# A change to a kernel

A Trainium2 kernel in raw Bass. Each change is traced through the code before it is run; then its result is given, and at the end why.

## The inputs

The reference program's inputs, by name, type and shape:

~~~text
x: float32 [4, 512, 512]
fside_BxS2xS2_0: float32 [4, 512, 512]
ctx_1024: float32 [4, 512, 256]
L0_attn_w_qa: float32 [512, 384]
L0_attn_q_norm_w: float32 [384]
L0_attn_w_qb: float32 [384, 3072]
L0_attn_w_kva: float32 [512, 192]
L0_attn_kv_norm_w: float32 [128]
L0_attn_w_kvb: float32 [128, 4096]
L0_attn_w_o: float32 [2048, 512]
L0_ffn_router_w: float32 [8, 512]
L0_ffn_w1: float32 [8, 512, 128]
L0_ffn_w2: float32 [8, 128, 512]
L0_ffn_w3: float32 [8, 512, 128]
~~~

## The kernel

This version passes the check below. Parts that the changes do not touch are left out, as marked.

~~~python
import concourse.bass as bass
from concourse import mybir
from contextlib import ExitStack
import math
B, L, D = 4, 512, 512
P = 128
TB = L // P
NT = B * TB
DC = D // P
H, DN, DR, DV = 16, 128, 64, 128
QL, KVL = 384, 128
QC = QL // P
AW = QL + KVL + DR
NPAIR = B * H // 2
GH = 8
E, FF = 8, 128
INNER = 256
# ... lines 18 to 20 left out
def decoder_layer(nc, x, fside, ctxw, w_qa, q_norm_w, w_qb, w_kva, kv_norm_w, w_kvb, w_o,
# ... lines 22 to 26 left out
    def sem(name):
        return es.enter_context(nc.semaphore(name))
    def at(t, off, n):
        return t[:, off:off + n]
    x1_dram = nc.dram_tensor("x_after_attention", (B, L, D), fp32, kind="Internal").ap()
    with es:
        ident16 = es.enter_context(nc.sbuf_tensor("ident16", [P, P], fp16))
        identb = es.enter_context(nc.sbuf_tensor("identb", [P, P], bf16))
        identf = es.enter_context(nc.sbuf_tensor("identf", [P, P], fp32))
        maskb = es.enter_context(nc.sbuf_tensor("maskb", [P, P], bf16))
        scal = es.enter_context(nc.sbuf_tensor("scal", [P, 40], fp32))
        banks = [es.enter_context(nc.psum_tensor(f"bank{i}", [P, 512], fp32)) for i in range(8)]
# ... lines 39 to 54 left out
        place = [0]
        def take(cols, dt=fp32):
            words = cols if dt in (fp32, u32) else (cols + 1) // 2
            a = arena[:, place[0]:place[0] + words]
            place[0] += words
            assert place[0] <= ARENA, place
            return a if dt == fp32 else a.bitcast(dt)
        WA = take(2 * DC * AW, fp16)
        WQ = take(2 * QC * H * DN, fp16)
        WR = take(2 * QC * H * DR, fp16)
        early_free = place[0]
# ... lines 66 to 68 left out
        fixed = place[0]
        OT = take(2 * 2 * GH * L, fp16)
        odd_at = place[0]
        CT_N, CN_N, KR_N = 2 * (QC + 1) * L, 2 * TB * KVL, 3 * L
        ODD_AT = 2 * place[0]
# ... lines 74 to 77 left out
        XA_AT = place[0]
# ... lines 79 to 82 left out
        prepared = place[0]
        EVEN_AT = 2 * place[0]
# ... lines 85 to 88 left out
        QR_AT = place[0]
        QR = take(2 * 3 * L, fp16)
        ROPEF = arena[:, QR_AT:QR_AT + 2 * TB * 2 * DR]
        XN_AT = place[0]
# ... lines 93 to 96 left out
        CH_AT = place[0]
# ... lines 98 to 110 left out
        place[0] = fixed
# ... lines 112 to 114 left out
        assert place[0] <= XA_AT
        place[0] = XA_AT + TB * D
        SA = take(DC * AW)
# ... lines 118 to 120 left out
        assert place[0] <= prepared
# ... lines 122 to 196 left out
        def walk(pair):
            for i in range(NPAIR):
                n = i // 2 + TB
                pair(i, i & 1, first=(i == 0), last=(i == NPAIR - 1),
                     prep=(n, (n >> 2) & 1, n & 3) if n < NT else None,
                     ahead=n + 1 if i & 1 and n + 1 < NT else None)
        def started(q):
            return not (isinstance(q, int) and q < 0)
        place[0] = 0
        WF = [take(TB * D) for _ in range(2)]
        XB = [take(TB * D) for _ in range(2)]
        NX = [take(TB * D)]
        WSB = [take(D) for _ in range(2)]
        sm = [take(100) for _ in range(2)]
        assert place[0] <= early_free
        place[0] = early_free
        WC = [take(TB * INNER) for _ in range(2)]
        W1S, W3S = take(E * D), take(E * D)
        W1B, W3B, W2B = (take(E * D, bf16) for _ in range(3))
        assert place[0] <= odd_at
        place[0] = odd_at
        QX = [take(TB * D, bf16) for _ in range(2)]
        QXT = [take(DC * L, bf16) for _ in range(2)]
        QWT = [take(DC * L, bf16) for _ in range(2)]
        assert place[0] <= XA_AT
        place[0] = XA_AT + TB * D
        SG = [take(TB * INNER) for _ in range(2)]
        AG = [take(TB * INNER) for _ in range(2)]
        assert place[0] <= prepared
        place[0] = prepared
        moe = place[0]
        NX.append(take(TB * D))
        HF = [take(TB * D) for _ in range(2)]
        assert place[0] <= XN_AT
        place[0] = XN_AT
        XB += [take(TB * D), XA]
        assert place[0] <= CH_AT
        place[0] = CH_AT
        RWN = take(D)
        RT = take(DC * E)
        AMT = [t[:, 0:32] for t in sm]
        AM = [t[:, 32:40] for t in sm]
        SS, RS = [t[:, 40:44] for t in sm], [t[:, 44:48] for t in sm]
        XM, WM = [t[:, 48:52] for t in sm], [t[:, 52:56] for t in sm]
        IV = [(t[:, 56:60], t[:, 86:90]) for t in sm]
        q6, qmv, qcar = sm[0][:, 60:84], sm[1][:, 60:68], sm[1][:, 68:69]
        pcar = sm[0][:, 84:85]
        qeps, qrs = sm[1][:, 70:74], sm[1][:, 74:78]
# ... lines 245 to 254 stand in the diff
        DZ, EZ, DEN, P1, P2, mcar2 = (ms[:, 72 + k:73 + k] for k in range(6))
        (wf_in, wc_in, w1_in, w3_in, w2_in, rw_in, w_cast) = (
            sem(n) for n in ("wf_in", "wc_in", "w1_in", "w3_in", "w2_in", "rw_in", "w_cast"))
        x_in = [sem(f"x_in{b}") for b in range(B - 1)]
        late_const = sem("late_const")
        q_stat, q_agg, q_var, q_rstd, q_norm = (sem(n) for n in ("q_stat", "q_agg", "q_var", "q_rstd", "q_norm"))
        c_t, c_max, c_own, c_pow, c_inv, c_bc = (sem(n) for n in ("c_t", "c_max", "c_own", "c_pow", "c_inv", "c_bc"))
        x_q, x_t, x_te, w_q, w_t, w_te = (sem(n) for n in ("x_q", "x_t", "x_te", "w_q", "w_t", "w_te"))
        qx_r, qw_r, v_bc, l_mm, l_out = (sem(n) for n in ("qx_r", "qw_r", "v_bc", "l_mm", "l_out"))
        w_row, x_own, w_own = (sem(n) for n in ("w_row", "x_own", "w_own"))
        act_s, act_m, wsb_made, x2_made = sem("act_s"), sem("act_m"), sem("wsb_made"), sem("x2_made")
        rt_t, rt_made = sem("rt_t"), sem("rt_made")
        m_stat, m_agg, m_var, m_rstd, m_norm, m_t, m_t32, m_tb = (
            sem(n) for n in ("m_stat", "m_agg", "m_var", "m_rstd", "m_norm", "m_t", "m_t32", "m_tb"))
        m_sc, m_own, m_dz, m_ez, m_w = (sem(n) for n in ("m_sc", "m_own", "m_dz", "m_ez", "m_w"))
        m_x, m_silu, m_h, m_ht, m_hte, m_y, m_out, y_out = (
            sem(n) for n in ("m_x", "m_silu", "m_h", "m_ht", "m_hte", "m_y", "m_out", "y_out"))
        LIN = ((D, 0), (INNER, 1))
        def batch_of(r, u):
            return r * 2 + u
        def layer_of(r, l, u):
            return r * 4 + (l * 2 + u)
        HALVES = [(r, l, u) for r in range(B // 2) for l in range(2) for u in range(2)]
        def preceding(h):
            k = HALVES.index(h)
            return HALVES[k - 1] if k > 0 else None
        def succeeding(h):
            r, l, u = h
            return (r, 1, u) if l == 0 else ((r + 1, 0, u) if r + 1 < B // 2 else None)
        def xall(n):
            return at(XB[n // TB], n % TB * D, D)
        def rounded_rows(l, u, kind):
            return QX[u] if kind == 0 else (WF[u] if l == 0 else WC[u]).bitcast(bf16)[:, 0:TB * D]
        def load_weights(sp, u, l, b, after=None):
            w, s, done = ((fside, WF, wf_in), (ctxw, WC, wc_in))[l]
            if after is not None:
                sp.wait_ge(w_t, after * TB + TB)
                sp.wait_ge(done, 32)
            sp.dma_start(s[u].rearrange("p (t n) -> p t n", t=TB),
                         w[b].rearrange("(t p) n -> p t n", p=P)).then_inc(done, 16)
        def load_rows(sp, b):
            sp.wait_ge(xa_out, 16 * (b + 1))
            sp.dma_start(XB[b].rearrange("p (t n) -> p t n", t=TB),
                         x1_dram[b].rearrange("(t p) n -> p t n", p=P)).then_inc(x_in[b], 16)
        def first_loads(sp):
            for k in range(4):
                sp.wait_ge(pt_in[k], 32 * NPAIR)
# ... lines 302 to 309 left out
        def later_sync(sp):
            sp.wait_ge(y_mm, NPAIR)
            for u in range(2):
                load_weights(sp, u, 1, batch_of(0, u))
            for c in range(DC):
                sp.dma_start(W1S.rearrange("p (c e f) -> p c e f", c=DC, e=E)[:, c],
                             w1[:, c * P:(c + 1) * P, :].rearrange("e p f -> p e f")).then_inc(w1_in, 16)
            sp.dma_start(RWN[0:E, :], router_w).then_inc(rw_in, 16)
            for c in range(DC):
                sp.dma_start(W3S.rearrange("p (c e f) -> p c e f", c=DC, e=E)[:, c],
                             w3[:, c * P:(c + 1) * P, :].rearrange("e p f -> p e f")).then_inc(w3_in, 16)
            for u in range(2):
                load_weights(sp, u, 0, batch_of(1, u), layer_of(0, 0, u))
            sp.wait_ge(w_cast, 1)
            sp.dma_start(W1S.rearrange("p (e n) -> p e n", e=E), w2.rearrange("e p n -> p e n")).then_inc(w2_in, 16)
            for u in range(2):
                load_weights(sp, u, 1, batch_of(1, u), layer_of(0, 1, u))
            for n in range(0, NT):
                sp.wait_ge(m_out, n + 1)
                sp.dma_start(out.rearrange("b l n -> (b l) n")[n * P:(n + 1) * P, :], xall(n)).then_inc(y_out, 16)
            sp.wait_ge(y_out, 16 * NT)
        def later_pool(pool):
            def root(r, l, u):
                c = LIN[l][0] // P
                pool.wait_ge(c_max, layer_of(r, l, u) + 1)
                pool.tensor_tensor(SS[u][:, 0:c], AM[u][:, 0:c], phalf[:, 0:c], ALU.pow).then_inc(c_pow, 1)
            def first_root(r, u):
                pool.wait_ge(q_var, r * 2 + u + 1)
                pool.tensor_tensor(qrs, qeps, half, ALU.pow).then_inc(q_rstd, 1)
                root(r, 0, u)
            def gate_product(r, u):
                for t in range(TB):
                    pool.wait_ge(act_s, (r * 2 + u) * TB + t + 1)
                    pool.tensor_tensor(AG[u][:, t * INNER:(t + 1) * INNER],
                                       SG[u][:, t * INNER:(t + 1) * INNER],
                                       HF[u][:, t * D + INNER:(t + 1) * D], ALU.mult).then_inc(act_m, 1)
            def residual(r, u):
                pool.wait_ge(l_out, layer_of(r, 1, u) * TB + TB)
                pool.tensor_tensor(pcar, half[:, 0:1], half[:, 0:1], ALU.mult)
                X = XB[batch_of(r, u)]
                pool.tensor_tensor(X, X, HF[u], ALU.add).then_inc(x2_made, 1)
            for u in range(2):
                first_root(0, u)
            for r, l, u in HALVES:
                if l == 0:
                    gate_product(r, u)
                    root(r, 1, u)
                else:
                    if r + 1 < B // 2:
# ... lines 359 to 365 stand in the diff
            def rstd_of(n):
                pool.wait_ge(m_var, n + 1)
                pool.tensor_tensor(mrs, meps, half[:, 0:1], ALU.pow).then_inc(m_rstd, 1)
            def second(n):
                pool.wait_ge(m_dz, n + 1)
                pool.tensor_tensor(EZ, eone, DZ, ALU.pow).then_inc(m_ez, 1)
            rstd_of(0)
            second(0)
            rstd_of(1)
            rstd_of(2)
            second(1)
            for n in range(1, NT - 2):
                rstd_of(n + 2)
                second(n + 1)
            second(NT - 1)
        def later_act(act):
            act.preload_act_table_set("silu_and_others")
            def cast(dst, src, loaded):
                act.wait_ge(loaded, DC * 16)
                act.activation(dst, src, ACT.Copy).then_inc(w_cast, 1)
            def rows_of(l, u, kind):
                return (NX[u] if l == 0 else AG[u]) if kind == 0 else HF[u]
            def rounded(r, l, u, kind):
                wid, li = LIN[l][0], layer_of(r, l, u)
                made, own = ((x_q, x_own), (w_q, w_own))[kind]
                stride = wid if kind == 0 else D
                rows, iv = rows_of(l, u, kind), IV[u][kind]
                act.wait_ge(own, li * 4 + 4)
                for t in range(TB):
                    w = rows[:, t * stride:t * stride + wid]
                    act.activation(w, w, ACT.Copy, bias=ROUND, scale=iv[:, t:t + 1]).then_inc(made, 1)
            def whole(r, l, u, kind):
                wid, li = LIN[l][0], layer_of(r, l, u)
                made, done = ((x_q, qx_r), (w_q, qw_r))[kind]
                stride = wid if kind == 0 else D
                rows = rows_of(l, u, kind)
                for t in range(TB):
                    act.wait_ge(made, li * TB + t + 1)
                    act.activation(rounded_rows(l, u, kind)[:, t * D:t * D + wid], rows[:, t * stride:t * stride + wid],
                                   ACT.Copy, bias=-ROUND).then_inc(done, 1)
            def transposed(r, l, u, kind):
                wid, li = LIN[l][0], layer_of(r, l, u)
                c = wid // P
                tr, te, dst = ((x_t, x_te, QXT), (w_t, w_te, QWT))[kind]
                for t in range(TB):
                    act.wait_ge(tr, li * TB + t + 1)
                    act.activation(dst[u].rearrange("p (c q) -> p c q", c=DC)[:, 0:c, t * P:(t + 1) * P],
                                   bankb[4 * u + t % 2][:, 0:wid].rearrange("p (c q) -> p c q", c=c),
                                   ACT.Copy).then_inc(te, 1)
            def output_scales(r, l, u):
                act.wait_ge(w_row, layer_of(r, l, u) + 1)
                act.activation(WSB[u], banks[4 * u + 2][:, :], ACT.Copy).then_inc(wsb_made, 1)
            def silu(r, u):
                for t in range(TB):
                    act.wait_ge(l_out, layer_of(r, 0, u) * TB + t + 1)
                    act.activation(SG[u][:, t * INNER:(t + 1) * INNER], HF[u][:, t * D:t * D + INNER], ACT.Silu)\
                        .then_inc(act_s, 1)
            for h in HALVES:
                r, l, u = h
                prev = preceding(h)
                rounded(r, l, u, 0)
                whole(r, l, u, 0)
                rounded(r, l, u, 1)
                if prev is not None and prev[1] == 0:
                    silu(prev[0], prev[2])
                transposed(r, l, u, 0)
                whole(r, l, u, 1)
                transposed(r, l, u, 1)
                output_scales(r, l, u)
                if h == (0, 1, 0):
# ... lines 436 to 443 stand in the diff
                act.activation(XT32, banks[0][:, :], ACT.Copy).then_inc(m_t32, 1)
            def silus(n):
                act.wait_ge(m_x, 2 * n + 1)
                for k in range(2):
                    last = act.activation(MSG[:, k * 512:(k + 1) * 512], banks[2 + k][:, :], ACT.Silu)
                last.then_inc(m_silu, 1)
            def evac(n):
                act.wait_ge(m_ht, n + 1)
                act.activation(MHT, bankb[6], ACT.Copy).then_inc(m_hte, 1)
            front(0)
            silus(0)
            front(1)
            for n in range(1, NT - 1):
                evac(n - 1)
                silus(n)
                front(n + 1)
            evac(NT - 2)
            silus(NT - 1)
            evac(NT - 1)
        def later_dve(dve, tail):
            def chain(sem_, turn, per):
                k = [0]
                def link(ins):
                    k[0] += 1
                    assert k[0] <= per
                    ins.then_inc(sem_, 1)
                    dve.wait_ge(sem_, turn * per + k[0])
                return link
            def norm_batch(r, u):
                s = r * 2 + u
                if s < B - 1:
                    dve.wait_ge(x_in[s], 16)
                else:
                    dve.wait_ge(y_added, NPAIR)
                X = XB[batch_of(r, u)]
                for t in range(TB):
                    last = dve.bn_stats(q6[:, 6 * t:6 * t + 6], xall(batch_of(r, u) * TB + t))
                last.then_inc(q_stat, 1)
                dve.wait_ge(q_stat, s + 1)
                dve.memset(qcar, 0.0)
                for t in range(TB):
                    last = dve.bn_aggr(qmv[:, 2 * t:2 * t + 2], q6[:, 6 * t:6 * t + 6])
                last.then_inc(q_agg, 1)
                dve.wait_ge(q_agg, s + 1)
                dve.tensor_scalar(qeps, qmv.rearrange("p (t a) -> p t a", a=2)[:, :, 1], 1e-5, None, ALU.add)\
                    .then_inc(q_var, 1)
                dve.wait_ge(q_rstd, s + 1)
                for t in range(TB):
# ... lines 492 to 494 left out
            def scales(r, l, u):
                wid, li = LIN[l][0], layer_of(r, l, u)
                c = wid // P
                link = chain(c_own, li, 4)
                am = AM[u]
                for t in range(2 * TB):
                    a = (TB + t if t < TB else t - TB) * 4
                    dve.wait_ge(c_t, li * 2 * TB + t + 1)
                    dve.tensor_reduce(AMT[u][:, a:a + c], banks[4 * u + t % 4][:, 0:wid].rearrange("p (c q) -> p c q", c=c),
                                      AX.X, ALU.max, apply_absolute_value=True).then_inc(c_bc, 1)
                dve.wait_ge(c_bc, li * 2 * TB + 2 * TB)
# ... lines 506 to 511 left out
                link(dve.reciprocal(am[:, 4:4 + c], am[:, 4:4 + c]))
                dve.tensor_tensor(am[:, 0:c], am[:, 0:c], am[:, 4:4 + c], ALU.mult).then_inc(c_max, 1)
                dve.wait_ge(c_pow, li + 1)
                link(dve.tensor_scalar(SS[u][:, 0:c], SS[u][:, 0:c], 1e-6, None, ALU.max))
                dve.reciprocal(RS[u][:, 0:c], SS[u][:, 0:c]).then_inc(c_inv, 1)
            def quantise(r, l, u, kind):
                wid, li = LIN[l][0], layer_of(r, l, u)
                own_ = (x_own, w_own)[kind]
                vlink = chain(own_, li, 4)
                src = (NX[u] if l == 0 else AG[u]) if kind == 0 else (WF[u] if l == 0 else WC[u])
                dst, sc = ((src, XM[u]), (HF[u], WM[u]))[kind]
                m3 = src.rearrange("p (t n) -> p t n", t=TB)
                d3 = dst.rearrange("p (t n) -> p t n", t=TB)
                iv = IV[u][kind]
                dve.wait_ge(v_bc, li * 2 + 1 + kind)
                if l == 0 and kind == 1 and r > 0:
                    dve.wait_ge(x2_made, r * 2 - 1 + u)
                for t in range(TB):
                    last = dve.tensor_tensor(d3[:, t, 0:wid], m3[:, t, :], banks[4 * u + 2 + kind][:, 0:wid], ALU.mult)
                vlink(last)
                vlink(dve.tensor_reduce(sc, d3[:, :, 0:wid], AX.X, ALU.max, apply_absolute_value=True))
                vlink(dve.tensor_scalar(sc, sc, 1e-6, 1.0 / QMAX, ALU.max, ALU.mult))
                dve.reciprocal(iv, sc).then_inc(own_, 1)
            def outputs(r, l, u):
                li = layer_of(r, l, u)
                dve.wait_ge(wsb_made, li + 1)
                dve.wait_ge(qw_r, li * TB + TB)
                for t in range(TB):
                    dve.wait_ge(l_mm, li * TB + t + 1)
                    dve.scalar_tensor_tensor(out=HF[u][:, t * D:(t + 1) * D], in0=banks[4 * u + t % 2][:, :],
                                             scalar=XM[u][:, t:t + 1], in1=WSB[u], op0=ALU.mult,
                                             op1=ALU.mult).then_inc(l_out, 1)
                if l == 1 and u == 1 and r + 1 == B // 2:
                    dve.wait_ge(l_out, li * TB + TB)
                    X = XB[batch_of(r, u)]
                    dve.tensor_tensor(X, X, HF[u], ALU.add).then_inc(x2_made, 1)
            tail(norm_batch, scales)
            for h in HALVES:
                r, l, u = h
                prev = preceding(h)
                quantise(r, l, u, 0)
                quantise(r, l, u, 1)
                if prev is None:
                    scales(0, 0, 1)
                else:
                    outputs(*prev)
                    after = succeeding(prev)
                    if after is not None:
# ... lines 560 to 567 stand in the diff
                dve.memset(mcar, 0.0)
                dve.bn_aggr(mmv, m6).then_inc(m_agg, 1)
                dve.wait_ge(m_agg, n + 1)
                dve.tensor_scalar(meps, mmv[:, 1:2], 1e-5, None, ALU.add).then_inc(m_var, 1)
            def apply(n):
                dve.wait_ge(m_rstd, n + 1)
                if not (n == 0):
                    dve.wait_ge(m_t, n)
                dve.tensor_scalar(MXT, xall(n), mmv[:, 0:1], mrs, ALU.subtract, ALU.mult).then_inc(m_norm, 1)
            def norm(n):
                stats(n)
                apply(n)
            def route(n):
                link = chain(m_own, n, 7)
                dve.wait_ge(m_sc, n + 1)
                link(dve.tensor_copy(SCO, banks[1][:, 0:E]))
                dve.memset(mcar2, 0.0)
                link(dve.max(MX, SCO))
                dve.tensor_tensor(DZ, MX[:, 1:2], MX[:, 0:1], ALU.subtract).then_inc(m_dz, 1)
                link(dve.max_index(IX, MX, SCO))
                link(dve.tensor_copy(IXF, IX))
                dve.wait_ge(m_ez, n + 1)
                link(dve.tensor_scalar(DEN, EZ, 1.0, None, ALU.add))
                link(dve.reciprocal(P1, DEN))
                link(dve.tensor_tensor(P2, P1, EZ, ALU.mult))
                dve.tensor_scalar(WV, IOTA, IXF[:, 0:1], P1, ALU.is_equal, ALU.mult)
                dve.tensor_scalar(WV2, IOTA, IXF[:, 1:2], P2, ALU.is_equal, ALU.mult).then_inc(m_w, 1)
                dve.wait_ge(m_w, 2 * n + 1)
                dve.tensor_tensor(WV, WV, WV2, ALU.add).then_inc(m_w, 1)
            def gate(n):
                dve.wait_ge(m_silu, n + 1)
                dve.wait_ge(m_x, 2 * n + 2)
                dve.wait_ge(m_w, 2 * n + 2)
                if not (n == 0):
                    dve.wait_ge(m_ht, n)
                for e in range(E):
                    o = (e % 4) * FF
                    last = dve.scalar_tensor_tensor(out=MH[:, e * FF:(e + 1) * FF],
                                                    in0=banks[4 + e // 4][:, o:o + FF], scalar=WV[:, e:e + 1],
                                                    in1=MSG[:, e * FF:(e + 1) * FF], op0=ALU.mult, op1=ALU.mult)
                last.then_inc(m_h, 1)
            def add_out(n):
                dve.wait_ge(m_y, n + 1)
# ... lines 611 to 620 stand in the diff
            for n in range(1, NT - 2):
                gate(n)
                stats(n + 2)
                add_out(n - 1)
                apply(n + 2)
                route(n + 1)
            gate(NT - 2)
            add_out(NT - 3)
            route(NT - 1)
            gate(NT - 1)
            add_out(NT - 2)
            add_out(NT - 1)
        def later_pe(pe, tail):
            def channels(r, l, u, kind):
                wid, li = LIN[l][0], layer_of(r, l, u)
                src = (NX[u] if l == 0 else AG[u]) if kind == 0 else (WF[u] if l == 0 else WC[u])
                if kind == 1:
                    pe.wait_ge(wf_in if l == 0 else wc_in, 32 * r + 32)
                    if li >= 2:
                        pe.wait_ge(l_out, (li - 1) * TB)
                for t in range(TB):
                    if kind == 0:
                        pe.wait_ge(q_norm if l == 0 else act_m, (r * 2 + u) * TB + t + 1)
                        pe.wait_ge(c_bc, li * 2 * TB + t + 1)
                    for q in range(wid // P):
                        last = pe.transpose(banks[4 * u + t][:, q * P:(q + 1) * P],
                                            src[:, t * wid + q * P:t * wid + (q + 1) * P], identf[:, :])
                    last.then_inc(c_t, 1)
            def spread(r, l, u):
                wid, li = LIN[l][0], layer_of(r, l, u)
                pe.wait_ge(c_inv, li + 1)
                for k, v in ((0, RS[u]), (1, SS[u])):
                    for q in range(wid // P):
                        last = pe.matmul(banks[4 * u + 2 + k][:, q * P:(q + 1) * P], v[:, q:q + 1].to_broadcast([P, P]),
                                         identf[:, :], start=True, stop=True)
                    last.then_inc(v_bc, 1)
            def quantised_t(r, l, u, kind):
                wid, li = LIN[l][0], layer_of(r, l, u)
                made, done, te = ((qx_r, x_t, x_te), (qw_r, w_t, w_te))[kind]
                for t in range(TB):
                    pe.wait_ge(made, li * TB + t + 1)
                    if t >= 2:
                        pe.wait_ge(te, li * TB + t - 1)
                    elif kind == 1:
                        pe.wait_ge(x_te, li * TB + TB)
                    for q in range(wid // P):
# ... lines 667 to 679 stand in the diff
                        pe.wait_ge(l_out, li * TB + t - 1)
                    for q in range(c):
                        last = pe.matmul(banks[4 * u + t % 2][:, :], QXT[u][:, q * L + t * P:q * L + (t + 1) * P],
                                         QWT[u][:, q * L:(q + 1) * L], start=(q == 0), stop=(q == c - 1))
                    last.then_inc(l_mm, 1)
            tail(channels, spread)
            for h in HALVES:
                prev = preceding(h)
# ... lines 688 to 693 stand in the diff
                    channels(*after, 1)
                quantised_t(*h, 0)
                if after is not None:
                    channels(*after, 0)
# ... lines 698 to 711 stand in the diff
                    pe.wait_ge(m_t32, n)
                for q in range(DC):
                    last = pe.transpose(banks[0][:, q * P:(q + 1) * P], MXT[:, q * P:(q + 1) * P], identf[:, :])
                last.then_inc(m_t, 1)
            def router(n):
                pe.wait_ge(m_t32, n + 1)
                if not (n == 0):
                    pe.wait_ge(m_own, 7 * n - 6)
                for q in range(DC):
                    last = pe.matmul(banks[1][:, 0:E], XT32[:, q * P:(q + 1) * P], RT[:, q * E:(q + 1) * E],
                                     start=(q == 0), stop=(q == DC - 1))
                last.then_inc(m_sc, 1)
            def up(n):
                pe.wait_ge(m_tb, n + 1)
                if not (n == 0):
                    pe.wait_ge(m_h, n)
                for w, bank in ((W1B, 2), (W3B, 4)):
                    for k in range(2):
                        for q in range(DC):
                            o = q * E * FF + k * 512
                            last = pe.matmul(banks[bank + k][:, :], XTB[:, q * P:(q + 1) * P], w[:, o:o + 512],
                                             start=(q == 0), stop=(q == DC - 1))
                    last.then_inc(m_x, 1)
            def hidden_t(n):
                pe.wait_ge(m_h, n + 1)
                for e in range(E):
                    last = pe.transpose(bankb[6][:, e * FF:(e + 1) * FF], MH[:, e * FF:(e + 1) * FF], identb[:, :])
                last.then_inc(m_ht, 1)
            def down(n):
                pe.wait_ge(m_hte, n + 1)
                if not (n == 0):
                    pe.wait_ge(m_out, n)
                for e in range(E):
                    last = pe.matmul(banks[7][:, :], MHT[:, e * FF:(e + 1) * FF], W2B[:, e * D:(e + 1) * D],
                                     start=(e == 0), stop=(e == E - 1))
# ... lines 747 to 752 stand in the diff
            hidden_t(0)
            for n in range(1, NT - 1):
                up(n)
                front(n + 1)
                down(n - 1)
                router(n + 1)
                hidden_t(n)
            up(NT - 1)
            down(NT - 2)
            hidden_t(NT - 1)
            down(NT - 1)
        block = es.enter_context(nc.Block())
        @block.sync
        def _(sp):
            def load_xa(b):
                src = x[b] if isinstance(b, int) else x[bass.ds(b, 1)].rearrange("a l n -> (a l) n")
                sp.dma_start(XA.rearrange("p (t n) -> p t n", t=TB),
                             src.rearrange("(t p) n -> p t n", p=P)).then_inc(xa_in, 16)
            sp.dma_start(SA.rearrange("p (c n) -> p c n", c=DC)[:, :, 0:QL],
                         w_qa.rearrange("(c p) n -> p c n", p=P)).then_inc(wa_in, 16)
            sp.dma_start(SA.rearrange("p (c n) -> p c n", c=DC)[:, :, QL:AW],
                         w_kva.rearrange("(c p) n -> p c n", p=P)).then_inc(wa_in, 16)
            load_xa(0)
            sp.dma_start(qnw, q_norm_w.rearrange("(c p) -> p c", p=P), allow_slow_non_contiguous=True).then_inc(nw_in, 16)
            sp.dma_start(knw, kv_norm_w.rearrange("(c p) -> p c", p=P), allow_slow_non_contiguous=True).then_inc(nw_in, 16)
            sp.dma_start(SK, w_kvb).then_inc(wk_in, 16)
            sp.dma_start(ROPE.rearrange("p (a d) -> p a d", d=DR),
                         rope_tab.rearrange("p (a h d) -> p a h d", h=2, d=DR)[:, :, 0, :]).then_inc(tab_in, 16)
            sp.dma_start(ROPEF, rope_tab).then_inc(tab_in, 16)
            sp.dma_start(SB.rearrange("p (c n) -> p c n", c=QC),
                         w_qb.rearrange("(c p) n -> p c n", p=P)).then_inc(wb_in, 16)
            sp.dma_start(SO.rearrange("p (h n) -> p h n", h=H),
                         w_o.rearrange("(h p) n -> p h n", p=P)).then_inc(wo_in, 16)
            def load_xt(n):
                if not (n == TB):
                    sp.wait_ge(xn_made, n)
                xf = x.rearrange("b l n -> (b l) n")
                src = xf[n * P:(n + 1) * P, :] if isinstance(n, int) else xf[n * P:(n + 1) * P, :]
                sp.dma_start(XT, src).then_inc(xt_in, 16)
            def store_xa(b):
                sp.wait_ge(y_added, 8 * b + 8)
                dst = x1_dram[b] if isinstance(b, int) else x1_dram[bass.ds(b, 1)].rearrange("a l n -> (a l) n")
                sp.dma_start(dst.rearrange("(t p) n -> p t n", p=P),
                             XA.rearrange("p (t n) -> p t n", t=TB)).then_inc(xa_out, 16)
            def reload_xa(b):
                sp.wait_ge(xa_out, 16 * b)
                load_xa(b)
            def turn_probs(i, g):
# ... lines 801 to 820 left out
        def _(pool):
# ... lines 822 to 824 left out
            for t, fill in ((ident16, 1.0), (identb, 1.0), (identf, 1.0)):
# ... lines 826 to 829 left out
            for t in (ident16, identb, identf):
# ... lines 831 to 854 left out
            def pair(i, j, first=False, last=False, prep=None, ahead=None):
                G = 8 * i
# ... lines 857 to 914 left out
        def _(act):
            act.preload_act_table_set("exp_and_others")
            def split_rope(k):
                src = SB.rearrange("p (c h n) -> p c h n", c=QC, h=H)[:, :, 8 * k:8 * k + 8, DN:DN + DR]
                dst = WR[:, 0:QC * H * DR].rearrange("p (c h n) -> p c h n", c=QC, h=H)[:, :, 8 * k:8 * k + 8, :]
                for c in range(QC):
                    last = act.activation(dst[:, c], src[:, c], ACT.Copy, scale=ainv[:, 3:4])
                last.then_inc(wr_hi, 1)
            def split_head(h, hp):
# ... lines 924 to 926 left out
                act.activation(HBT[:, hp * 768:hp * 768 + 384], banks[0][:, 0:384], ACT.Copy, scale=ainv[:, 3:4])
                for kv in range(2):
                    last = act.activation(HKT[:, hp * 512 + kv * 256:hp * 512 + kv * 256 + P],
                                          banks[1][:, kv * P:(kv + 1) * P], ACT.Copy, scale=ainv[:, 1 + kv:2 + kv])
                last.then_inc(hw_hi, 1)
            def split_out(h, hp):
                if not (h < 2):
                    act.wait_ge(hw_o, h - 1)
                act.activation(HO[:, hp * 1024:hp * 1024 + D], at(SO, h * D, D), ACT.Copy,
                               scale=ainv[:, 4:5]).then_inc(ho_hi, 1)
            def head_products(h, hp):
                act.wait_ge(hw_q, h + 1)
                q3 = WQ[:, 0:QC * H * DN].rearrange("p (c n) -> p c n", c=QC)
                act.activation(q3[:, :, h * DN:(h + 1) * DN], banks[2][:, 0:384].rearrange("p (c n) -> p c n", c=QC),
                               ACT.Copy).then_inc(hw_qh, 1)
                act.wait_ge(hw_o, h + 1)
                act.activation(wo(0, h), banks[3][:, :], ACT.Copy).then_inc(hw_oh, 1)
            def prep_hi(n):
# ... lines 945 to 947 left out
                act.activation(XH[:, 0:D], XN, ACT.Copy).then_inc(xn_hi, 1)
            def prep_te(n, bank=P_BANK):
                act.wait_ge(xn_t, n + 1)
                act.activation(XNT, bank16[bank][:, :], ACT.Copy).then_inc(xn_te, 1)
# ... lines 952 to 957 left out
            def prep_scale(n):
# ... lines 959 to 961 left out
                act.activation(CF[:, 0:QL], banks[P_BANK][:, 0:QL], ACT.Copy, scale=srq[:, 0:1])
                act.activation(CF[:, QL:QL + KVL], banks[Y_BANK][:, 0:KVL], ACT.Copy,
                               scale=srq[:, 1:2]).then_inc(cf_made, 1)
            def prep_cn(n, par, tile):
                act.wait_ge(ch_lo, n + 1)
                act.activation(part_cn(par, tile), CH.rearrange("p (l c) -> p l c", l=2)[:, :, QL:QL + KVL],
                               ACT.Copy).then_inc(cn_made, 1)
# ... lines 969 to 976 left out
            def out_hi(Hd):
                gpar, slot = (Hd >> 3) & 1, Hd & 7
                act.wait_ge(pv_mm, Hd + 1)
                act.activation(ot(gpar, 0, slot, 0, L), banks[O_BANK][:, :], ACT.Copy).then_inc(o_hi, 1)
            def qn_hi_(Hd, h):
                act.wait_ge(qn_mm, Hd + 1)
                act.activation(qn(h, 0, 0, L), banks[Q_BANK][:, :], ACT.Copy).then_inc(qn_hi, 1)
            def rope_swap(i):
# ... lines 985 to 987 left out
                for a in range(0, P, 64):
                    for o in (0, 32):
                        last = act.activation(RSW[a + o:a + o + 32, :], banks[R_BANK][a + 32 - o:a + 64 - o, :], ACT.Copy)
                last.then_inc(r_swap, 1)
            def rope_hi(i, par):
# ... lines 993 to 995 left out
                act.activation(RHI, RT1, ACT.Copy).then_inc(r_own, 1)
                for h in range(2):
                    o = (par * 3 + h) * L
                    for a in range(0, P, DR):
                        last = act.activation(QR[a:a + DR, o:o + L], RT1[h * DR:(h + 1) * DR, :], ACT.Copy)
                last.then_inc(r_hi, 1)
            def pair(i, j, first=False, last=False, prep=None, ahead=None):
                G = 8 * i
# ... lines 1004 to 1048 left out
            def norm_weights(c):
# ... lines 1050 to 1052 left out
                act.activation(w, w, ACT.Copy, scale=qnw[:, c:c + 1]).then_inc(normed, 1)
            prep_hi(0)
            act.wait_ge(units, 1)
            act.activation(WA[:, 0:DC * AW], SA, ACT.Copy, scale=ainv[:, 0:1]).then_inc(wa_hi, 1)
# ... lines 1057 to 1060 left out
            act.activation(COST, banks[0][:, :], ACT.Copy).then_inc(tab_made, 1)
            act.activation(SINT, banks[1][:, :], ACT.Copy).then_inc(tab_made, 1)
# ... lines 1063 to 1107 left out
        def _(dve):
# ... lines 1109 to 1113 left out
            def units_of_latents():
# ... lines 1115 to 1125 left out
                dve.scalar_tensor_tensor(out=WA[:, DC * AW:2 * DC * AW], in0=SA, scalar=ainv[:, 0:1],
                                         in1=WA[:, 0:DC * AW], op0=ALU.mult, op1=ALU.subtract).then_inc(wa_lo, 1)
# ... lines 1128 to 1230 left out
            def row_scale(G, g):
                k = g & 3
                dve.wait_ge(s_exp, G + 1)
                dve.reciprocal(RC[:, k:k + 1], SUM[:, k:k + 1]).then_inc(s_rc, 1)
                dve.wait_ge(s_rc, G + 1)
                dve.tensor_scalar(R4[:, k:k + 1], RC[:, k:k + 1], PSCALE, None, ALU.mult).then_inc(s_r4, 1)
# ... lines 1237 to 1269 left out
            def pair(i, j, first=False, last=False, prep=None, ahead=None):
                G = 8 * i
                for g in range(8):
                    row_max(G + g, g)
                    if (j, g) == (0, 0):
                        if not first:
                            row_scale(G - 1, 7)
# ... lines 1277 to 1279 left out
                    if (j, g) == (0, 1):
                        row_scale(G, 0)
# ... lines 1282 to 1286 left out
                    if (j, g) == (0, 2):
                        row_scale(G + 1, 1)
# ... lines 1289 to 1293 left out
                    if (j, g) == (0, 3):
                        row_scale(G + 2, 2)
# ... lines 1296 to 1300 left out
                    if (j, g) == (0, 4):
                        row_scale(G + 3, 3)
# ... lines 1303 to 1308 left out
                    if (j, g) == (0, 5):
                        row_scale(G + 4, 4)
# ... lines 1311 to 1314 left out
                    if (j, g) == (0, 6):
                        row_scale(G + 5, 5)
# ... lines 1317 to 1322 left out
                    if (j, g) == (0, 7):
                        row_scale(G + 6, 6)
                        probs_hi(i, 6)
                        probs_lo(G + 6, 6)
                    if (j, g) == (1, 0):
                        if not first:
                            row_scale(G - 1, 7)
# ... lines 1330 to 1332 left out
                    if (j, g) == (1, 1):
                        row_scale(G, 0)
                        probs_hi(i, 0)
                        probs_lo(G, 0)
                    if (j, g) == (1, 2):
                        row_scale(G + 1, 1)
# ... lines 1339 to 1341 left out
                    if (j, g) == (1, 3):
                        row_scale(G + 2, 2)
# ... lines 1344 to 1347 left out
                    if (j, g) == (1, 4):
                        row_scale(G + 3, 3)
# ... lines 1350 to 1355 left out
                    if (j, g) == (1, 5):
                        row_scale(G + 4, 4)
# ... lines 1358 to 1363 left out
                    if (j, g) == (1, 6):
                        row_scale(G + 5, 5)
# ... lines 1366 to 1369 left out
                    if (j, g) == (1, 7):
                        row_scale(G + 6, 6)
# ... lines 1372 to 1451 left out
            row_scale(8 * NPAIR - 1, 7)
# ... lines 1453 to 1467 left out
        def _(pe):
            pe.wait_ge(const_made, 12)
            def transpose_head(h):
# ... lines 1471 to 1475 left out
                for c in range(QC):
                    o = c * H * (DN + DR) + h * (DN + DR)
                    pe.transpose(banks[0][:, c * P:(c + 1) * P], SB[:, o:o + DN], identf[:, :])
                for kv in range(2):
                    last = pe.transpose(banks[1][:, kv * P:(kv + 1) * P], at(SK, h * 256 + kv * P, P), identf[:, :])
# ... lines 1481 to 1503 left out
            def prep_mm(n):
                pe.wait_ge(xn_te, n + 1)
                for lo, wid, bank, done in ((0, QL, P_BANK, qa_mm), (QL, KVL + DR, Y_BANK, kv_mm)):
                    k = 0
                    for c in range(DC):
                        for a, b in TRI:
                            w = (b * DC + c) * AW + lo
                            last = pe.matmul(banks[bank][:, 0:wid], XNT[:, (a * DC + c) * P:(a * DC + c + 1) * P],
                                             WA[:, w:w + wid], start=(k == 0), stop=(k == 3 * DC - 1))
# ... lines 1513 to 1540 left out
            def rope_tables():
                pe.wait_ge(tab_in, 32)
                for n in range(2 * TB):
                    last = pe.transpose(banks[n // TB][:, n % TB * P:(n % TB + 1) * P], ROPEF[:, n * P:(n + 1) * P],
                                        identf[:, :])
# ... lines 1546 to 1724 left out
def kernel(**inputs):
# ... lines 1726 to 1735 left out
    args.append(nc.dram_tensor("out_0", (B, L, D), _mybir.dt.float32, kind="ExternalOutput").ap())
# ... lines 1737 to 1739 left out
~~~

## The check

Each version is built for the chip and then run in the instruction-level simulator with its race detector on. The run must end, and the outputs must be finite and agree with the reference within bounds. A version can fail by a data race, a semaphore race, a deadlock, NaN or inf, wrong values, a read of memory that it has not written, or a refusal by the build. The simulator fills memory that was never written with NaN and refuses most reads of bytes that still belong to an earlier tile. The race detector takes semaphore waits and drains, with what follows from them, as order. Queue order serves between TensorE's matmuls and transposes, except in the row-tile case below; on another engine it does not order a compute instruction's write after an earlier compute instruction's read, whatever the distance. It also counts as data races, when nothing orders them, two engines on one PSUM bank and 32-partition quadrant, reads included; two matmuls from different row tiles of one tiling mode into one bank and quadrant; and two Pool instructions in which different Q7 cores both read or both write the same 16 partitions, the cores being counted from each operand's start partition. A wait on an engine's compute instruction covers its earlier compute instructions. Most reads of SBUF or PSUM bytes last written under another tensor's name are refused, padding included.

## Change 1, to the kernel above

~~~diff
--- before.py
+++ after.py
@@ -245,10 +245,12 @@
         place[0] = moe
         MXT = take(D)
         XT32, XTB = take(D), take(D, bf16)
+        MH = take(E * FF, bf16)
+        ms = take(100)
+        assert place[0] <= moe + TB * D
+        place[0] = moe + TB * D
         MSG = take(E * FF)
-        MH = take(E * FF, bf16)
         MHT = take(E * FF, bf16)
-        ms = take(100)
         m6, mmv, mcar, meps, mrs = ms[:, 0:6], ms[:, 6:8], ms[:, 8:9], ms[:, 9:10], ms[:, 10:11]
         SCO, MX, IXF, IOTA, WV, WV2 = (ms[:, 16 + 8 * k:24 + 8 * k] for k in range(6))
         IX = ms[:, 64:72].bitcast(u32)
@@ -359,7 +361,7 @@
                         first_root(r + 1, u)
                     if r + 1 < B // 2 or u == 0:
                         residual(r, u)
-            pool.wait_ge(x2_made, B)
+            pool.wait_ge(x_own, 4 * layer_of(B // 2 - 1, 1, 0))
             for e in range(E):
                 last = pool.memset(IOTA[:, e:e + 1], float(e))
             last.then_inc(late_const, 1)
@@ -436,8 +438,9 @@
                     cast(W1B, W1S, w1_in)
                 if h == (0, 1, 1):
                     cast(W3B, W3S, w3_in)
-            act.wait_ge(w2_in, 16)
-            act.activation(W2B, W1S, ACT.Copy).then_inc(w_cast, 1)
+                if h == (1, 0, 1):
+                    act.wait_ge(w2_in, 16)
+                    act.activation(W2B, W1S, ACT.Copy).then_inc(w_cast, 1)
             def front(n):
                 act.wait_ge(m_t, n + 1)
                 act.activation(XTB, banks[0][:, :], ACT.Copy).then_inc(m_tb, 1)
@@ -560,8 +563,6 @@
                         if after[1] == 0:
                             norm_batch(after[0], after[2])
                         scales(*after)
-            outputs(*HALVES[-1])
-            dve.wait_ge(x2_made, B)
             def stats(n):
                 dve.bn_stats(m6, xall(n)).then_inc(m_stat, 1)
                 dve.wait_ge(m_stat, n + 1)
@@ -611,10 +612,13 @@
                 dve.tensor_tensor(xall(n), banks[7][:, :], xall(n), ALU.add).then_inc(m_out, 1)
             dve.wait_ge(late_const, 1)
             dve.wait_ge(rt_t, 1)
-            dve.tensor_copy(RT, banks[7][:, 0:DC * E]).then_inc(rt_made, 1)
+            dve.tensor_copy(RT, banks[3][:, 0:DC * E]).then_inc(rt_made, 1)
+            dve.wait_ge(x2_made, 1)
             norm(0)
             route(0)
             norm(1)
+            outputs(*HALVES[-1])
+            dve.wait_ge(x2_made, B)
             gate(0)
             norm(2)
             route(1)
@@ -667,13 +671,15 @@
                         last = pe.transpose(bankb[4 * u + t % 2][:, q * P:(q + 1) * P],
                                             rounded_rows(l, u, kind)[:, t * D + q * P:t * D + (q + 1) * P], identb[:, :])
                     last.then_inc(done, 1)
-            def layer(r, l, u):
-                c, li = LIN[l][0] // P, layer_of(r, l, u)
+            def row_scale(r, l, u):
+                li = layer_of(r, l, u)
                 pe.wait_ge(w_own, li * 4 + 4)
                 for q in range(TB):
                     last = pe.matmul(banks[4 * u + 2][:, q * P:(q + 1) * P], WM[u][:, q:q + 1].to_broadcast([P, P]),
                                      identf[:, :], start=True, stop=True)
                 last.then_inc(w_row, 1)
+            def layer(r, l, u):
+                c, li = LIN[l][0] // P, layer_of(r, l, u)
                 pe.wait_ge(w_te, li * TB + TB)
                 for t in range(TB):
                     if t >= 2:
@@ -688,6 +694,7 @@
                 if prev is None:
                     after = (0, 0, 1)
                 else:
+                    row_scale(*prev)
                     layer(*prev)
                     after = succeeding(prev)
                 if after is not None:
@@ -698,14 +705,13 @@
                 quantised_t(*h, 1)
                 if after is not None:
                     spread(*after)
-            layer(*HALVES[-1])
+            row_scale(*HALVES[-1])
             pe.wait_ge(rw_in, 16)
-            pe.wait_ge(x2_made, B)
+            pe.wait_ge(l_out, (layer_of(B // 2 - 1, 1, 0) + 1) * TB)
             for q in range(DC):
-                last = pe.transpose(banks[7][:, q * E:(q + 1) * E], RWN[0:E, q * P:(q + 1) * P], identf[0:E, 0:E])
+                last = pe.transpose(banks[3][:, q * E:(q + 1) * E], RWN[0:E, q * P:(q + 1) * P], identf[0:E, 0:E])
             last.then_inc(rt_t, 1)
             pe.wait_ge(rt_made, 1)
-            pe.wait_ge(w_cast, 3)
             def front(n):
                 pe.wait_ge(m_norm, n + 1)
                 if not (n == 0):
@@ -747,6 +753,9 @@
                 last.then_inc(m_y, 1)
             front(0)
             router(0)
+            layer(*HALVES[-1])
+            pe.wait_ge(w_cast, 3)
+            pe.wait_ge(l_out, B * 2 * TB)
             up(0)
             front(1)
             router(1)
~~~

### Trace

1. Hunks in order.
 - Arena: MH and ms move ahead of MSG. MXT, XT32, XTB, MH, ms lie inside `moe .. moe+TB*D`; MSG, MHT start at `moe+TB*D`.
 - Pool: the wait before the IOTA memsets becomes `x_own >= 24` instead of `x2_made >= 4`.
 - ACT: the W2B cast moves into the loop at h=(1,0,1).
 - DVE: `outputs(*HALVES[-1])` and the `x2_made` wait for B move behind norm(1). RT is copied from banks[3], and a wait `x2_made >= 1` precedes norm(0).
 - PE: `row_scale` is split from `layer`. The router-weight transposes go to banks[3] behind `l_out >= 28`. `layer` of the last half, `w_cast >= 3` and `l_out >= 32` follow router(0).

2. Space. Sizes in words: 512+512+256+512+100 = 1892, within 2048, so the assert holds. This span is NX[1], which was taken first at `prepared`. MSG 1024 + MHT 512 = 1536 falls in HF[0] (moe+2048..4096). HF[1] (moe+4096..6144) holds no MoE buffer. This matters because the late `outputs` writes HF[1] for u=1.

3. Does Pool overwrite live NX[1] data with IOTA? IOTA is ms columns 40..47, word 1832 of NX[1], inside row block t=3. HALVES has li 0..7, and x_own rises by 4 per layer, so 24 is reached by the reciprocal of li=5, (1,0,1). ACT's `rounded` and `whole` of (1,0,1) still work on NX[1] after that. By itself the wait would not protect them.
 Pool's preceding operation is residual(1,0), behind `l_out >= 6*4+4 = 28`. DVE's `outputs(1,1,0)` makes that count after `dve.wait_ge(wsb_made, 7)`, and ACT issues the seventh `output_scales` after whole(1,0,1,0). The wait chain orders the memsets after ACT's uses of NX[1]; PE's earlier channel transposes are covered through c_t.

4. Are MXT, ms, XT32 and XTB written too early? DVE itself has taken `wsb_made >= 7` before stats(0) and apply(0), so NX[1] is dead for MXT and ms. ACT writes XTB and XT32 in its own front(0), after m_t, which follows DVE's MXT write. MH is written in gate(0), later still.

5. Is HF[0] free when silus(0) writes MSG? Its last reader is Pool: `pool.tensor_tensor(X, X, HF[u], ALU.add)` in residual(1,0). PE no longer waits for `x2_made >= 4`, and `l_out >= 32` is DVE's count, not Pool's. The suspicion is real until `dve.wait_ge(late_const, 1)` is considered. late_const is incremented by the last IOTA memset, which Pool issues after residual(1,0), and under the check a wait on a compute instruction covers that engine's earlier compute instructions. DVE then makes rt_made, PE waits for it, and ACT follows through m_t and m_x. The write of MSG is ordered after the read, and MHT is written later than MSG.

6. norm(0) and norm(1) read tiles 0 and 1 of XB[0]. The wait `x2_made >= 1` is met by residual(0,0), Pool's first increment. DVE's own increment comes later in its program, so it cannot satisfy that wait. For B = 4 all three Pool increments and DVE's one are needed, so the count is unambiguous. Tile 4, the first of batch 1, is read after this wait.

7. PSUM at the early MoE start. Half u=0 owns banks 0..3, u=1 owns 4..7.
 - Bank 3 was last written by spread(1,1,0) and read by quantise(1,1,0,1). PE's `l_out >= 28` covers that DVE read. RT is copied from bank 3 before rt_made, which PE awaits. The Trainium skill's PSUM page makes simultaneous engine access to one bank and quadrant an error; here waits separate the accesses.
 - The 8-row transposes share one row tile; the wait before them covers the older full-height writes, and the rt_made wait stands before up(0).
 - Banks 0 and 1 were read by outputs(1,1,0), also under 28. front(0) uses bank 0 and router(0) bank 1.
 - row_scale(last) writes bank 6 after `w_own >= 32`, which is after DVE read that bank in quantise.
 - layer(last) uses banks 4 and 5 after `w_te >= 32`; its t=2 waits for `l_out >= 29`.
 - up(0) writes banks 2..5. Banks 4 and 5 are covered by `l_out >= 32`, bank 2's ACT read by `m_tb >= 1`, bank 3 by rt_made.
 - Bank 6 for hidden_t(0): ACT's output_scales(1,1,1) precedes its front(0), which PE awaited.
 - Bank 7's DVE read in quantise(1,1,1,1) is earlier than w_own 32.

8. Can the new interleaving hang?
 - ACT ends its loop with output_scales(1,1,1), needing w_row 8. row_scale(last) supplies it before front(0), which is what the split achieves.
 - PE then waits for `l_out >= 28`; DVE produces it inside its loop without needing anything from layer(last).
 - DVE waits for late_const (Pool, reachable from l_out 28) and rt_t (PE), then makes norm(0). PE runs front(0), ACT m_t32, PE router(0), DVE route(0).
 - Pool runs rstd_of(0), second(0), rstd_of(1), matching norm(0), route(0), norm(1). apply(1) needs m_t 1, already made.
 - outputs(last) needs wsb_made 8, qw_r 32 and l_mm 29..32. PE issues layer(last) after router(0), with no wait on norm(1) for t=0 and t=1; its t=2 waits for `l_out >= 29`, which DVE makes after norm(1). Then up(0) proceeds and gate(0) receives m_silu and m_x 2. No cycle appears.

9. The late outputs. HF[1] held rounded weights that ACT's whole(1,1,1,1) reads; `qw_r >= 32` closes that. XM[1] and WSB[1] lie in sm and in the early area, untouched by MoE scratch. The addition into XB[3] waits for `l_out >= 32`.

10. The W2B cast. Sync loads w2 into W1S after `w_cast >= 1`, made at (0,1,0). Its preceding load waits need w_t 4 and 8, from r=0, l=0, and `wf_in` 32, from Sync's own first loads. At (1,0,1) ACT can therefore wait for w2_in without a loop. Increments 1, 2, 3 of w_cast remain in ACT order. PE's wait for 3 stands before up(0), the first use of W1B and W3B, and before down(0) for W2B. front(0) and router(0) read only MXT, XT32, RT and the identity. Copy operands here are SBUF to SBUF and legal for ScalarE.

11. Same-engine hazards in DVE's tail. stats(1) writes mmv after a wait on its own m_stat 2, which covers apply(0)'s read. MXT's rewrite by apply(1) waits for m_t 1. The arithmetic and its order are unchanged, so values should not move.

12. The riskiest new access is silus(0) writing MSG over HF[0] while residual(1,0) may read it, closed by `dve.wait_ge(late_const, 1)`. IOTA over NX[1] is next, closed by residual's wait for 28. No fault remains in the printed lines; a pass is expected.

Verdict before the run: it passes the check (chance of passing: 88 in 100).

### Result

The version passed the check.

## Why change 1 passed

A near version deadlocked:

~~~text
DeadlockException: Deadlock detected!
simulate(): machine quiescent with 70 timeline(s) still parked — deadlock:
  core 0 I-16466: parked on SemWait { wait: SyncWait { sync_type: semaphore, id: 234, ant_name: Some("m_t32"), wait_mode: sem_ge_imm, wait_value: Some(1), wait_reg: None }, receive_overhead_ns: 29 }
  core 0 I-1715: parked on SemWait { wait: SyncWait { sync_type: semaphore, id: 238, ant_name: Some("m_dz"), wait_mode: sem_ge_imm, wait_value: Some(1), wait_reg: None }, receive_overhead_ns: 35 }
[cut]
~~~

From that version to this one:

~~~diff
--- before.py
+++ after.py
@@ -672,6 +672,6 @@
                                             rounded_rows(l, u, kind)[:, t * D + q * P:t * D + (q + 1) * P], identb[:, :])
                     last.then_inc(done, 1)
-            def layer(r, l, u):
-                c, li = LIN[l][0] // P, layer_of(r, l, u)
+            def row_scale(r, l, u):
+                li = layer_of(r, l, u)
                 pe.wait_ge(w_own, li * 4 + 4)
                 for q in range(TB):
@@ -679,4 +679,6 @@
                                      identf[:, :], start=True, stop=True)
                 last.then_inc(w_row, 1)
+            def layer(r, l, u):
+                c, li = LIN[l][0] // P, layer_of(r, l, u)
                 pe.wait_ge(w_te, li * TB + TB)
                 for t in range(TB):
@@ -693,4 +695,5 @@
                     after = (0, 0, 1)
                 else:
+                    row_scale(*prev)
                     layer(*prev)
                     after = succeeding(prev)
@@ -703,4 +706,5 @@
                 if after is not None:
                     spread(*after)
+            row_scale(*HALVES[-1])
             pe.wait_ge(rw_in, 16)
             pe.wait_ge(l_out, (layer_of(B // 2 - 1, 1, 0) + 1) * TB)
~~~

The easiest place to break was the move of `layer(*HALVES[-1])` behind `router(0)` on PE. ACT finishes its loop before its own `front(0)`. The last pass ends in `output_scales(1, 1, 1)`, which holds at `act.wait_ge(w_row, layer_of(r, l, u) + 1)`, a wait for 8. PE's `router(0)` holds at `pe.wait_ge(m_t32, n + 1)`, and only ACT's `front(0)` makes m_t32.

So the eighth w_row increment must be issued on PE before `router(0)`. `row_scale(*HALVES[-1])` in the old place of `layer` does that; it needs only `w_own` 32, which DVE gives in its loop.

In the near version those matmuls were still inside `layer`, hence behind `router(0)`: PE waited for ACT's m_t32 and ACT for PE's w_row. The message shows both consequences: I-16466 parked on m_t32 >= 1, which is the wait in `router(0)`, and I-1715 on m_dz >= 1, likely Pool's `second(0)`, starved because `route(0)` lacks m_sc. ACT's w_row wait is not among the printed lines, so that half of the cycle is read from the code. The rule is the code's own: each engine runs its program in order, and the waits must not form a cycle. The hunk with `row_scale(*prev)` keeps w_row supplied for the earlier halves.

On a chip. No chip run of this version is shown, and a pass in the simulator leaves that open.

The trace in hindsight. Step 8 decided it: it runs ACT to `output_scales(1,1,1)`, finds that it needs w_row 8, and names the split as what supplies it before `front(0)`; the near version's deadlock confirms exactly that. The recounted values hold: w_own 32, l_out 28 and 32, x_own 24 and IOTA at word 1832. The result also settles, for the simulator only, the doubts of steps 3 and 5: IOTA over NX[1] and MSG over HF[0] raised no race.

To carry over. When a block is moved later on one engine's queue, list every semaphore increment inside it and check whether another engine must meet one of them before it can make what the code now placed ahead of the block waits for.
